# A change to a kernel

A Trainium2 kernel in raw Bass. Each change is traced through the code before it is run; then its result is given, and at the end why.

## The inputs

From the reference program:

~~~python
kernel_name = 'mk_conv_seq_d4_conv_nhwc256_r4_f5834a'
~~~

The reference program's inputs, by name, type and shape:

~~~text
x: float32 [32, 56, 56, 64]
L1_conv_w1: float32 [1, 1, 64, 128]
L1_conv_b1: float32 [128]
L1_conv_g1: float32 [128]
L1_conv_be1: float32 [128]
L1_conv_m1: float32 [128]
L1_conv_v1: float32 [128]
L1_conv_w2: float32 [3, 3, 4, 128]
L1_conv_b2: float32 [128]
L1_conv_g2: float32 [128]
L1_conv_be2: float32 [128]
L1_conv_m2: float32 [128]
L1_conv_v2: float32 [128]
L1_conv_w3: float32 [1, 1, 128, 64]
L1_conv_b3: float32 [64]
L2_conv_mask_matrix: float32 [64, 64, 64]
L2_conv_norm1_w: float32 [64]
L2_conv_norm1_b: float32 [64]
L2_conv_qkv_w: float32 [192, 64]
L2_conv_qkv_b: float32 [192]
L2_conv_rpb_table: float32 [225, 8]
L2_conv_proj_w: float32 [64, 64]
L2_conv_proj_b: float32 [64]
L2_conv_norm2_w: float32 [64]
L2_conv_norm2_b: float32 [64]
L2_conv_fc1_w: float32 [256, 64]
L2_conv_fc1_b: float32 [256]
L2_conv_fc2_w: float32 [64, 256]
L2_conv_fc2_b: float32 [64]
L3_conv_ln1_g: float32 [64]
L3_conv_ln1_b: float32 [64]
L3_conv_dw_w: float32 [3, 3, 1, 64]
L3_conv_dw_b: float32 [64]
L3_conv_dwln_g: float32 [64]
L3_conv_dwln_b: float32 [64]
L3_conv_off_w: float32 [64, 288]
L3_conv_off_b: float32 [288]
L3_conv_mask_w: float32 [64, 144]
L3_conv_mask_b: float32 [144]
L3_conv_inproj_w: float32 [64, 64]
L3_conv_inproj_b: float32 [64]
L3_conv_outproj_w: float32 [64, 64]
L3_conv_outproj_b: float32 [64]
L3_conv_ln2_g: float32 [64]
L3_conv_ln2_b: float32 [64]
L3_conv_fc1_w: float32 [64, 256]
L3_conv_fc1_b: float32 [256]
L3_conv_fc2_w: float32 [256, 64]
L3_conv_fc2_b: float32 [64]
~~~

## The kernel

This version passes the check below. Parts that the changes do not touch are left out, as marked.

~~~python
from contextlib import ExitStack
import numpy as np
import concourse.bass as bass
from concourse import mybir
F32 = mybir.dt.float32
BF16 = mybir.dt.bfloat16
ALU = mybir.AluOpType
ACT = mybir.ActivationFunctionType
AX = mybir.AxisListType
B, HW, C = 32, 56, 64
T = HW * HW
ROWS = 8
CH = HW // ROWS
N = ROWS * HW
TP = 112
TILES = T // TP
TPC = N // TP
WIN = 8
NW = HW // WIN
HEADS, HD = 8, 8
G, KP = 16, 9
UNITS = G * KP
PAIRS = UNITS // 2
OBLK = UNITS * 2 // 32
FBLK = -(-UNITS // 32)
PPB = 16
WROWS = 32
LEAD = 8
CYC = 128
PASSES = 64 // WROWS
EPS = {"epsb": 1e-3, "eps2": 1e-5, "eps3": 1e-6}
PAD = HW + 2
XR = 68
_COLS = [
# ... lines 35 to 44 left out
COL = {}
# ... lines 46 to 49 left out
NCOL = _at
def build(nc, x, consts, coords, selb, out):
    with ExitStack() as ctx:
        def sb(name, shape, dt=F32):
            return ctx.enter_context(nc.sbuf_tensor(name, shape, dt))
        psum = ctx.enter_context(nc.psum_tensor("psum", [128, 8, 512], F32))
        sems = {}
        def S(name):
            if name not in sems:
                sems[name] = ctx.enter_context(nc.semaphore("s_" + name))
            return sems[name]
        K = sb("consts_sb", [128, NCOL])
        SELB = sb("selb_sb", [96, 8 * 3 * 128], BF16)
        def k(name, rows=128, lo=0, n=None, row0=0):
            at, size = COL[name]
            return K[row0:row0 + rows, at + lo:at + (size if n is None else lo + n)]
        ident = k("ident")
        xN = sb("xN", [TP, TILES, C])
        shared = sb("shared", [128, T])
        xT = shared[0:C, :]
        T2 = shared[:, 0:FBLK * N].rearrange("p (f n) -> p f n", f=FBLK)
        y0T = sb("y0T", [C, T])
        y2T = y0T
        h1p = sb("h1p", [128, PAD, PAD])
        xinP = sb("xinP", [C, PAD, PAD])
        imgF = sb("imgF", [128, C, CYC])
        imgW = sb("imgW", [128, C, WROWS])
        bnp = sb("bnp", [128, 9])
        g64 = sb("g64", [C, 3 * 64 + 4])
# ... lines 79 to 81 left out
        y2a = sb("y2a", [C, N])
        y2c = sb("y2c", [C, N])
        y3c = y2a
# ... lines 85 to 95 left out
        def take(n, rows=128):
            area[0] += n
            return work[0:rows, area[0] - n:area[0]]
# ... lines 99 to 103 left out
        orest = take(2 * N, 96).rearrange("p (b n) -> p b n", b=2)
        mX = take(TPC * FBLK * 128, TP).rearrange("p (t r) -> p t r", t=TPC)
        area[0] = 0
        aX, hX = (take(2 * N).rearrange("p (b n) -> p b n", b=2) for _ in range(2))
        aY, hY, prod = (take(4 * N).rearrange("p (b s n) -> p b s n", b=2, s=2) for _ in range(3))
        st = sb("st", [128, 6, 8])
        oS = sb("oS", [128, 64])
        oS2 = sb("oS2", [128, 64])
        gl = sb("gl", [128, 2, N])
        xin = sb("xin", [C, N])
        x1c = sb("x1c", [XR, N])
        ohi = sb("ohi", [96, 2, N], BF16)
        omid = sb("omid", [96, 2, N], BF16)
        O3 = sb("O3", [96, OBLK, N], BF16)
        orng = sb("orng", [32, 2 * OBLK])
        over = sb("over", [32, 2 * OBLK + 1])
        omax = sb("omax", [1, 1])
        npass = sb("npass", [1, 1], mybir.dt.int32)
        mst = sb("mst", [TP, 3, TPC * G])
        maskE = sb("maskE", [128, FBLK, N])
        ycol = sb("ycol", [128, 1])
        oN = sb("oN", [TP, TPC, C])
        def bank(b, rows=128, n=N, row0=0, at=0):
            return psum[row0:row0 + rows, b, at:at + n]
        def pair_of(b):
            return psum[:, b:b + 2, 0:N]
        def winview(ap, order):
            if order == "window":
                return ap.rearrange("p (w r c) -> p w r c", w=NW, r=ROWS)
            return ap.rearrange("p (r w c) -> p w r c", w=NW, r=ROWS)
        def bc(ap, shape):
            return ap.broadcast_to(shape)
        x_dram = x.rearrange("b (t p) c -> b p t c", p=TP)
        out_dram = out.rearrange("b (t p) c -> b p t c", p=TP)
        def pair(P):
            return [(2 * P + s) // KP for s in (0, 1)], P // 8, P // PPB
        last_pair = [min(PPB * (f + 1), PAIRS) - 1 for f in range(FBLK)]
        held = {}
        def wait_apart(eng, sem, value):
            if id(eng) not in held:
                held[id(eng)] = eng.alloc_register("awaited")
            eng.reg_add(held[id(eng)], value, 0)
            eng.wait_ge(S("consts"), 32)
            eng.wait_ge(sem, held[id(eng)])
        block = ctx.enter_context(nc.Block())
        @block.sync
        def _(sp):
            sp.dma_start(K[:], consts).then_inc(S("consts"), 16)
            sp.dma_start(SELB[:], selb).then_inc(S("consts"), 16)
            with sp.Fori(0, B) as i:
                sp.wait_ge(S("gram"), i)
                sp.dma_start(xN[:], x_dram[i]).then_inc(S("xN"), 16)
                with sp.Fori(0, CH) as t:
                    c = i * CH + t
# ... lines 158 to 163 left out
        def _(pe):
            mm = nc.tensor.matmul
            def ln(name, src, c1):
                mm(bank(0, C), k("center", C), src, start=True, stop=True).then_inc(S(name + "_cen"), 1)
                wait_apart(pe, S(name + "_sq"), c1)
                mm(bank(1, C), k("mean", C), sq[:], start=True, stop=True).then_inc(S(name + "_var"), 1)
            def mlp(name, src, w1, w2, c1):
                wait_apart(pe, S(name + "_in"), c1)
                mm(bank(2), k(w1, C, 0, 128), src, start=True, stop=True)
                mm(bank(3), k(w1, C, 128, 128), src, start=True, stop=True).then_inc(S(name + "_h"), 1)
                pe.wait_ge(S(name + "_gelu"), c1)
                mm(bank(4, C), k(w2, 128, 0, 64), gl[:, 0, :], start=True, stop=False)
                mm(bank(4, C), k(w2, 128, 64, 64), gl[:, 1, :], start=False, stop=True).then_inc(S(name + "_out"), 1)
            pe.wait_ge(S("consts"), 32)
            passes = pe.alloc_register("passes_pe")
            pe.reg_mov(passes, 0)
            with pe.Fori(0, B) as i:
# ... lines 181 to 196 left out
                with pe.Fori(0, CH) as t:
                    c = i * CH + t
                    pe.wait_ge(S("h1"), c)
                    mm(bank(0), attnT[:], xT[:, bass.ds(t * N, N)], start=True, stop=True).then_inc(S("y0_ps"), 1)
                    pe.wait_ge(S("y0"), c + 1)
                    mm(bank(1), k("w1", C), y0T[:, bass.ds(t * N, N)], start=True, stop=True).then_inc(S("h1_ps"), 1)
                wait_apart(pe, S("h1"), i * CH + CH)
                with pe.Fori(0, CH) as t:
# ... lines 205 to 213 left out
                    pe.wait_ge(S("h2"), c1)
                    mm(bank(3, C), k("w3"), h2c[:], start=True, stop=True).then_inc(S("y1_ps"), 1)
                    wait_apart(pe, S("y1"), c1)
                    ln("n1", y1c[:], c1)
# ... lines 218 to 227 left out
                    pe.wait_ge(S("xf"), c1)
                    mm(bank(0), k("wq"), XS, start=True, stop=True).then_inc(S("qk_ps"), 1)
                    mm(bank(1), k("wk"), XS, start=True, stop=True).then_inc(S("qk_ps"), 1)
                    pe.wait_ge(S("q"), c1)
                    for w in range(NW):
# ... lines 233 to 247 left out
                        for br in range(2):
                            for hp in range(4):
                                m = mm(bank(7, 64, 16, 64 * br, 16 * hp),
                                       pT[:, 128 * hp + 64 * br:128 * hp + 64 * br + 64],
                                       vS[:, 64 * br + 16 * hp:64 * br + 16 * hp + 16],
                                       start=(hp == 0), stop=(hp == 3), skip_group_check=True)
                        m.then_inc(S("o_ps"), 1)
                        pe.wait_ge(S("o"), cw + 1)
                        m = mm(bank(2, 64, 64, 0, 64 * w), oS2[:], k("idft"), start=(w == 0), stop=(w == NW - 1),
                               skip_group_check=True)
                    m.then_inc(S("oT_ps"), 1)
                    wait_apart(pe, S("oT"), c1)
                    mm(bank(3, C), k("proj", C), oT, start=True, stop=True).then_inc(S("proj_ps"), 1)
                    pe.wait_ge(S("y2a"), c1)
                    ln("n2", y2a[:], c1)
                    mlp("m2", ln_out[:], "fc1", "fc2", c1)
                    pe.wait_ge(S("y2"), c1)
                    ln("l1", y2c[:], c1)
                    wait_apart(pe, S("xin"), c1)
                    for r in range(ROWS):
                        for half in (0, 64):
                            m = mm(bank(5, HW, C, half, C * r), xin[:, HW * r:HW * r + HW], k("inw", C),
                                   start=(r == 0), stop=(r == ROWS - 1), skip_group_check=True)
                    m.then_inc(S("img_ps"), 1)
                wait_apart(pe, S("xinP"), i * CH + CH)
                with pe.Fori(0, CH) as t:
                    c = i * CH + t
                    c1 = c + 1
                    pe.wait_ge(S("oN"), c)
                    for tap in range(9):
                        m = mm(bank(2), k("dw", C, 128 * tap, 128),
                               xinP[:, bass.ds(t * ROWS + tap // 3, ROWS), tap % 3:tap % 3 + HW],
                               start=(tap == 0), stop=(tap == 8))
                    m.then_inc(S("dw_ps"), 1)
                    pe.wait_ge(S("dw"), c1)
                    ln("dl", dwc[:], c1)
                    pe.wait_ge(S("x1"), c1)
                    wait_apart(pe, S("coords"), 16 * c + 16)
                    for u in range(TPC):
                        m = mm(bank(2 + u // 2, TP, UNITS, 0, UNITS * (u % 2)), x1c[:, TP * u:TP * u + TP],
                               k("mask", XR), start=(u % 2 == 0), stop=(u % 2 == 1), skip_group_check=True)
                    m.then_inc(S("logits_ps"), 1)
                    for b in range(OBLK):
                        if b >= 2:
                            pe.wait_ge(S("orest"), c * OBLK + b - 1)
                        m = mm(bank(b % 2, 96), k("off", XR, 96 * b, 96), x1c[:], start=True, stop=True)
                        m.then_inc(S("off_ps"), 1)
                    wait_apart(pe, S("over"), c1)
                    mm(bank(7, 1, 32), over[:, 2 * OBLK:2 * OBLK + 1], k("ident", 32, 0, 32), start=True,
                       stop=True).then_inc(S("logits"), 1)
                    for f in range(FBLK):
                        pe.wait_ge(S("mX"), c1)
                        if f >= 2:
                            wait_apart(pe, S("maskE"), c * FBLK + f - 1)
                        for u in range(TPC):
                            m = nc.tensor.transpose(bank(4 + f % 2, 128, TP, 0, TP * u),
                                                    mX[:, u, 128 * f:128 * f + 128], k("ident", TP, 0, TP))
                        m.then_inc(S("mask_ps"), 1)
                    pe.wait_ge(S("osplit"), c * OBLK + OBLK)
                    pe.wait_ge(S("maskE"), c * FBLK + FBLK)
                    wait_apart(pe, S("npass"), c1)
                    todo = pe.value_load(npass[0:1, 0:1], min_val=1, max_val=PASSES)
                    with pe.Fori(0, todo) as h:
                        n = pe.snap(passes, min_val=0, max_val=PASSES * B * CH)
                        for P in range(PAIRS + 3):
                            if P < PAIRS:
                                pe.wait_ge(S("abs"), n * PAIRS + P)
                                gs, ob, f = pair(P)
                                for kind in range(3):
                                    lo = ((P % 8) * 3 + kind) * 128
                                    m = mm(bank(kind), SELB[:, lo:lo + 128], O3[:, ob, :], start=True, stop=True)
                                m.then_inc(S("spread"), 1)
                            if P >= 3:
                                R = P - 3
                                f = R // PPB
                                pe.wait_ge(S("prod"), n * PAIRS + R + 1)
                                if R % PPB == 0 and f >= 2:
                                    pe.wait_ge(S("T2"), n * FBLK + f - 1)
                                for s in (0, 1):
                                    unit = 2 * R + s - 32 * f
                                    q, kk = unit % 4, unit // 4
                                    ks = (4 if f == FBLK - 1 else 8)
                                    m = mm(bank(5 + f % 2, 32, N, 32 * q), k("sumy", 128, 28 - 4 * kk, 32),
                                           prod[:, R % 2, s, :], start=(kk == 0), stop=(kk == ks - 1),
                                           tile_position=(0, 32 * q), skip_group_check=True)
                                m.then_inc(S("sumyd"), 1)
                            if 1 <= P <= PAIRS:
                                Q = P - 1
                                gs, ob, f = pair(Q)
                                if Q == 0:
                                    pe.wait_ge(S("imgW"), n + 1)
                                pe.wait_ge(S("hat"), n * PAIRS + Q + 1)
                                pe.wait_ge(S("prod"), n * PAIRS + Q)
                                for s in (0, 1):
                                    m = mm(bank(3 + s), imgW[64 * s:64 * s + HW, 4 * gs[s]:4 * gs[s] + 4, :],
                                           hX[64 * s:64 * s + HW, Q % 2, :], start=True, stop=True)
                                m.then_inc(S("sumx"), 1)
                        pe.wait_ge(S("T2"), n * FBLK + FBLK)
                        for f in range(FBLK):
                            m = mm(bank(7, C), k("outw", 128, 64 * f, 64), T2[:, f, :], start=(f == 0),
                                   stop=(f == FBLK - 1))
                        m.then_inc(S("y3_ps"), 1)
                        pe.reg_add(passes, passes, 1)
                    pe.wait_ge(S("y3"), pe.snap(passes, min_val=1, max_val=PASSES * B * CH))
                    ln("l2", y3c[:], c1)
                    mlp("m3", ln_out[:], "f1", "f2", c1)
                    wait_apart(pe, S("y4"), c1)
                    for u in range(TPC):
                        m = nc.tensor.transpose(bank(0, TP, C, 0, C * u), y4c[:, TP * u:TP * u + TP], k("ident", C, 0, C))
                    m.then_inc(S("oN_ps"), 1)
        @block.scalar
        def _(act):
            fn = nc.scalar.activation
            def ln(name, eps, c1):
                act.wait_ge(S(name + "_cen"), c1)
                fn(xc[:], bank(0, C), ACT.Copy)
                fn(sq[:], bank(0, C), ACT.Square).then_inc(S(name + "_sq"), 1)
                act.wait_ge(S(name + "_var"), c1)
                fn(std[:], bank(1, C), ACT.Sqrt, bias=k(eps, C)).then_inc(S(name + "_sd"), 1)
            def gelu(name, b1, c1):
                act.wait_ge(S(name + "_h"), c1)
                for j in range(2):
                    m = fn(gl[:, j, :], bank(2 + j), ACT.Gelu, bias=k(b1, 128, j, 1))
                m.then_inc(S(name + "_gelu"), 1)
# ... lines 372 to 377 left out
            with act.Fori(0, B) as i:
# ... lines 379 to 411 left out
                with act.Fori(0, CH) as t:
                    c = i * CH + t
                    c1 = c + 1
                    act.wait_ge(S("dw_ps"), c1)
                    fn(dwc[:], bank(2, C), ACT.Identity, bias=k("dwb", C)).then_inc(S("dw"), 1)
                    ln("dl", "eps3", c1)
                    act.wait_ge(S("dl_n"), c1)
                    fn(x1c[0:64, :], xn[:], ACT.Gelu, bias=k("dwbeta", C)).then_inc(S("x1"), 1)
                    for b in range(OBLK):
                        act.wait_ge(S("off_ps"), c * OBLK + b + 1)
                        if b >= 2:
                            act.wait_ge(S("osplit"), c * OBLK + b - 1)
                        fn(O3[0:32, b, :], bank(b % 2, 32), ACT.Copy)
                        fn(ohi[:, b % 2, :], bank(b % 2, 96), ACT.Copy).then_inc(S("ohi"), 1)
                    act.wait_ge(S("mshift"), c1)
                    fn(eN, lg, ACT.Exp).then_inc(S("mexp"), 1)
                    for f in range(FBLK):
                        act.wait_ge(S("mask_ps"), c * FBLK + f + 1)
                        fn(maskE[:, f, :], bank(4 + f % 2), ACT.Copy).then_inc(S("maskE"), 1)
                    wait_apart(act, S("npass"), c1)
                    todo = act.value_load(npass[0:1, 0:1], min_val=1, max_val=PASSES)
                    with act.Fori(0, todo) as h:
                        n = act.snap(passes, min_val=0, max_val=PASSES * B * CH)
                        act.wait_ge(S("imgW"), n + 1)
                        for P in range(PAIRS):
                            act.wait_ge(S("spread"), n * PAIRS + P + 1)
                            if P >= 2:
                                act.wait_ge(S("hat"), n * PAIRS + P - 1)
                            fn(aX[:, P % 2, :], bank(0), ACT.Abs, bias=k("xneg"))
                            fn(aY[:, P % 2], pair_of(1), ACT.Abs, bias=ycol[:]).then_inc(S("abs"), 1)
                        act.reg_add(passes, passes, 1)
                    ln("l2", "eps3", c1)
                    gelu("m3", "f1b", c1)
        @block.vector
        def _(dve):
            v = nc.vector
            def ln(name, gamma, c1):
                dve.wait_ge(S(name + "_sd"), c1)
                v.reciprocal(rstd[:], std[:]).then_inc(S(name + "_r"), 1)
                dve.wait_ge(S(name + "_r"), c1)
                v.scalar_tensor_tensor(xn[:], xc[:], k(gamma, C), rstd[:], ALU.mult, ALU.mult) \
                    .then_inc(S(name + "_n"), 1)
            dve.wait_ge(S("consts"), 32)
            for j in range(2):
                b_, g_, be_, m_, v_ = (k("bn", 128, 5 * j + q, 1) for q in range(5))
                dve.wait_ge(S("bnsd"), j + 1)
                v.reciprocal(bnp[:, 6 + j:7 + j], bnp[:, 4 + j:5 + j]).then_inc(S("bnt"), 1)
                v.tensor_tensor(bnp[:, 8:9], b_, m_, ALU.subtract).then_inc(S("bnt"), 1)
                dve.wait_ge(S("bnt"), 2 * j + 2)
                v.tensor_tensor(bnp[:, 2 * j:2 * j + 1], bnp[:, 6 + j:7 + j], g_, ALU.mult).then_inc(S("bn"), 1)
                dve.wait_ge(S("bn"), 2 * j + 1)
                v.scalar_tensor_tensor(bnp[:, 2 * j + 1:2 * j + 2], bnp[:, 8:9], bnp[:, 2 * j:2 * j + 1], be_,
                                       ALU.mult, ALU.add).then_inc(S("bn"), 1)
                dve.wait_ge(S("bn"), 2 * j + 2)
            dve.wait_ge(S("cleared"), 5)
            passes = dve.alloc_register("passes_dve")
            dve.reg_mov(passes, 0)
            with dve.Fori(0, B) as i:
                dve.wait_ge(S("gram"), i + 1)
                v.tensor_reduce(g64[:, 192:193], bank(0, C, C), AX.X, ALU.max).then_inc(S("gmx"), 1)
                dve.wait_ge(S("gmx"), i + 1)
                v.tensor_scalar(g64[:, 193:194], g64[:, 192:193], -C ** -0.5, None, ALU.mult).then_inc(S("gmax"), 1)
                dve.wait_ge(S("gexp"), i + 1)
                v.reciprocal(g64[:, 195:196], g64[:, 194:195]).then_inc(S("grec"), 1)
                dve.wait_ge(S("grec"), i + 1)
                v.scalar_tensor_tensor(g64[:, 128:192], g64[:, 0:64], g64[:, 195:196], k("ident", C, 0, C),
                                       ALU.mult, ALU.add).then_inc(S("attn"), 1)
                dve.wait_ge(S("attnT_ps"), i + 1)
                v.tensor_copy(attnT[:, 0:C], bank(3, C, C)).then_inc(S("attnT"), 1)
                with dve.Fori(0, CH) as t:
# ... lines 482 to 490 left out
                    v.tensor_scalar(winview(XS[0:64, :], "window"), winview(xn[:], "raster"), k("n1b", C), None,
                                    ALU.add).then_inc(S("xs"), 1)
                    dve.wait_ge(S("xw_ps"), c1)
                    v.tensor_copy(xwN, bank(2, 64)).then_inc(S("xw"), 1)
                    dve.wait_ge(S("qk_ps"), 2 * c + 1)
                    v.tensor_scalar(qS, bank(0), k("bq"), HD ** -0.5, ALU.add, ALU.mult).then_inc(S("q"), 1)
                    for w in range(NW):
                        cw = c * NW + w
                        dve.wait_ge(S("score_ps"), cw + 1)
                        v.tensor_tensor(sS, bank(4, 128, 512), k("rel"), ALU.add).then_inc(S("biased"), 1)
                        dve.wait_ge(S("v_ps"), cw + 1)
                        v.tensor_tensor(vS[:], bank(5, 128, 128), k("vmask"), ALU.mult).then_inc(S("v"), 1)
                        dve.wait_ge(S("biased"), cw + 1)
                        s3 = sS.rearrange("p (h m) -> p h m", h=HEADS)
# ... lines 505 to 521 left out
                        v.tensor_tensor(oS[:].rearrange("p (h d) -> p h d", h=HEADS),
                                        bank(7, 128, 64).rearrange("p (h d) -> p h d", h=HEADS),
                                        bc(st[:, 5, :].rearrange("p (h o) -> p h o", o=1), (128, 8, 8)),
                                        ALU.mult).then_inc(S("on"), 1)
                        dve.wait_ge(S("on"), cw + 1)
                        v.tensor_tensor(oS2[:], oS[:], k("bv"), ALU.add).then_inc(S("o"), 1)
                    dve.wait_ge(S("oT_ps"), c1)
                    v.tensor_copy(winview(oT, "raster"), winview(bank(2, 64), "window")).then_inc(S("oT"), 1)
                    dve.wait_ge(S("proj_ps"), c1)
                    v.scalar_tensor_tensor(y2a[:], bank(3, C), k("projb", C), y1c[:], ALU.add, ALU.add) \
                        .then_inc(S("y2a"), 1)
                    ln("n2", "n2w", c1)
                    dve.wait_ge(S("n2_n"), c1)
                    v.tensor_scalar(ln_out[:], xn[:], k("n2b", C), None, ALU.add).then_inc(S("m2_in"), 1)
                    dve.wait_ge(S("m2_out"), c1)
                    v.scalar_tensor_tensor(y2c[:], bank(4, C), k("fc2b", C), y2a[:], ALU.add, ALU.add) \
                        .then_inc(S("y2"), 1)
                    ln("l1", "l1g", c1)
                    dve.wait_ge(S("l1_n"), c1)
                    v.tensor_scalar(xin[:], xn[:], k("l1b", C), None, ALU.add).then_inc(S("xin"), 1)
                    dve.wait_ge(S("img_ps"), c1)
                    inb = bc(k("inb").rearrange("p (o c) -> p o c", o=1), (128, ROWS, C))
# ... lines 544 to 549 left out
                with dve.Fori(0, CH) as t:
# ... lines 551 to 566 left out
                    for b in range(OBLK + 1):
                        if b < OBLK:
                            dve.wait_ge(S("ohi"), c * OBLK + b + 1)
                            v.tensor_reduce(orng[:, b:b + 1], bank(b % 2, 32), AX.X, ALU.max)
                            v.tensor_reduce(orng[:, OBLK + b:OBLK + b + 1], bank(b % 2, 32), AX.X, ALU.min)
                            v.tensor_tensor(orest[:, b % 2, :], bank(b % 2, 96), ohi[:, b % 2, :], ALU.subtract) \
                                .then_inc(S("orest"), 1)
                        if b >= 1:
                            b1 = b - 1
                            dve.wait_ge(S("omid"), c * OBLK + b1 + 1)
                            v.tensor_copy(O3[32:64, b1, :], omid[32:64, b1 % 2, :])
                            v.tensor_tensor(O3[64:96, b1, :], orest[64:96, b1 % 2, :], omid[64:96, b1 % 2, :],
                                            ALU.subtract).then_inc(S("osplit"), 1)
                    dve.wait_ge(S("osplit"), c * OBLK + OBLK)
                    at = COL["rowhi"][0]
                    v.tensor_scalar(over[:, 0:OBLK], orng[:, 0:OBLK], K[0:32, bass.ds(t + at, 1)],
                                    k("isrow", 32, 0, 1), ALU.subtract, ALU.mult)
                    v.tensor_scalar(over[:, OBLK:2 * OBLK], orng[:, OBLK:2 * OBLK], K[0:32, bass.ds(t + at + CH, 1)],
                                    k("isrow", 32, 1, 1), ALU.subtract, ALU.mult).then_inc(S("over2"), 1)
                    dve.wait_ge(S("over2"), c1)
                    v.tensor_reduce(over[:, 2 * OBLK:2 * OBLK + 1], over[:, 0:2 * OBLK], AX.X, ALU.max) \
# ... lines 588 to 590 left out
                    dve.wait_ge(S("omax"), c1)
                    v.tensor_scalar(npass[:], omax[:], 0.0, 1.0, ALU.is_gt, ALU.add).then_inc(S("npass"), 1)
                    dve.wait_ge(S("mexp"), c1)
                    e3 = eN.rearrange("p t (g q) -> p (t g) q", q=KP)
                    v.tensor_reduce(mst[:, 1, :], e3, AX.X, ALU.add).then_inc(S("msum"), 1)
                    dve.wait_ge(S("msum"), c1)
                    v.reciprocal(mst[:, 2, :], mst[:, 1, :]).then_inc(S("mrec"), 1)
                    dve.wait_ge(S("mrec"), c1)
                    v.tensor_tensor(mN.rearrange("p t (g q) -> p (t g) q", q=KP), e3,
                                    bc(mst[:, 2, :].rearrange("p (g o) -> p g o", o=1), (TP, TPC * G, KP)),
                                    ALU.mult).then_inc(S("mN"), 1)
                    dve.wait_ge(S("mN"), c1)
                    v.memset(mX[:, :, 128 * (FBLK - 1):].rearrange("p t (q r) -> p t q r", q=4)[:, :, :, 16:32], 0.0)
                    for f in range(FBLK):
                        ks = min(8, (UNITS - 32 * f) // 4)
                        for q in range(4):
                            dst = mX[:, :, 128 * f + 32 * q:128 * f + 32 * q + 4 * ks] \
                                .rearrange("p t (k c) -> p t k c", c=4)
                            src = mN[:, :, 32 * f:32 * f + 4 * ks].rearrange("p t (k c) -> p t k c", c=4)[:, :, :, q:q + 1]
                            m = v.tensor_copy(dst, bc(src, (TP, TPC, ks, 4)))
                    m.then_inc(S("mX"), 1)
                    v.tensor_scalar(y3c[:], y2T[:, bass.ds(t * N, N)], k("outb", C), None, ALU.add) \
                        .then_inc(S("y3i"), 1)
                    wait_apart(dve, S("npass"), c1)
                    todo = dve.value_load(npass[0:1, 0:1], min_val=1, max_val=PASSES)
                    with dve.Fori(0, todo) as h:
                        n = dve.snap(passes, min_val=0, max_val=PASSES * B * CH)
                        for P in range(PAIRS + 5):
                            if P < PAIRS:
                                dve.wait_ge(S("abs"), n * PAIRS + P + 1)
                                if P >= 2:
                                    dve.wait_ge(S("sumx"), n * PAIRS + P - 1)
                                    dve.wait_ge(S("prod"), n * PAIRS + P - 1)
                                v.tensor_scalar(hX[:, P % 2, :], aX[:, P % 2, :], 1.0, 1.0, ALU.min, ALU.subtract)
                                v.tensor_scalar(hY[:, P % 2], aY[:, P % 2], 1.0, 1.0, ALU.min, ALU.subtract) \
                                    .then_inc(S("hat"), 1)
                            if 1 <= P <= PAIRS:
                                Q = P - 1
                                dve.wait_ge(S("sumx"), n * PAIRS + Q + 1)
                                dve.wait_ge(S("hat"), n * PAIRS + Q + 1)
                                if Q >= 2:
                                    dve.wait_ge(S("sumyd"), n * PAIRS + Q - 1)
                                v.tensor_tensor(prod[:, Q % 2], pair_of(3), hY[:, Q % 2], ALU.mult) \
                                    .then_inc(S("prod"), 1)
                            if P - 5 in last_pair:
                                f = last_pair.index(P - 5)
                                dve.wait_ge(S("sumyd"), n * PAIRS + last_pair[f] + 1)
                                v.tensor_tensor(T2[:, f, :], bank(5 + f % 2), maskE[:, f, :], ALU.mult) \
                                    .then_inc(S("T2"), 1)
                        dve.wait_ge(S("y3_ps"), n + 1)
                        dve.wait_ge(S("y3i"), c1)
                        dve.wait_ge(S("y3"), n)
                        v.tensor_tensor(y3c[:], bank(7, C), y3c[:], ALU.add).then_inc(S("y3"), 1)
                        dve.reg_add(passes, passes, 1)
                    ln("l2", "l2g", c1)
                    dve.wait_ge(S("l2_n"), c1)
                    v.tensor_scalar(ln_out[:], xn[:], k("l2b", C), None, ALU.add).then_inc(S("m3_in"), 1)
                    dve.wait_ge(S("m3_out"), c1)
                    v.scalar_tensor_tensor(y4c[:], bank(4, C), k("f2b", C), y3c[:], ALU.add, ALU.add) \
                        .then_inc(S("y4"), 1)
                    dve.wait_ge(S("oN_ps"), c1)
                    dve.wait_ge(S("stored"), 16 * c)
                    v.tensor_copy(oN[:].rearrange("p t c -> p (t c)"), bank(0, TP, TPC * C)).then_inc(S("oN"), 1)
        @block.gpsimd
        def _(pool):
            g = nc.gpsimd
            g.memset(h1p[:], 0.0).then_inc(S("cleared"), 1)
            g.memset(xinP[:], 0.0).then_inc(S("cleared"), 1)
            g.memset(imgF[:], 0.0).then_inc(S("cleared"), 1)
            g.memset(attnT[:], 0.0).then_inc(S("cleared"), 1)
            g.memset(imgW[:], 0.0).then_inc(S("cleared"), 1)
            pool.wait_ge(S("cleared"), 5)
            pool.wait_ge(S("consts"), 32)
            passes = pool.alloc_register("passes_pool")
            pool.reg_mov(passes, 0)
            with pool.Fori(0, B) as i:
                with pool.Fori(0, CH) as t:
# ... lines 668 to 670 left out
                    for w in range(NW):
                        cw = c * NW + w
                        pool.wait_ge(S("score_ps"), cw)
                        g.tensor_tensor(kexp.rearrange("p (h m) -> p h m", h=HEADS),
                                        bc(kS[:, 64 * w:64 * w + 64].rearrange("p (o m) -> p o m", o=1), (128, 8, 64)),
                                        bc(k("hmask").rearrange("p (h o) -> p h o", o=1), (128, 8, 64)),
                                        ALU.mult).then_inc(S("kexp"), 1)
                    wait_apart(pool, S("y2"), c1)
                    g.tensor_copy(y2T[:, bass.ds(t * N, N)], y2c[:]).then_inc(S("y2T"), 1)
                    wait_apart(pool, S("xin"), c1)
                    g.tensor_copy(xinP[:, bass.ds(t * ROWS + 1, ROWS), 1:1 + HW],
                                  xin[:].rearrange("p (r c) -> p r c", c=HW)).then_inc(S("xinP"), 1)
                with pool.Fori(0, CH) as t:
                    c = i * CH + t
                    c1 = c + 1
                    for b in range(OBLK):
                        wait_apart(pool, S("orest"), c * OBLK + b + 1)
                        if b >= 2:
                            wait_apart(pool, S("osplit"), c * OBLK + b - 1)
                        g.tensor_copy(omid[:, b % 2, :], orest[:, b % 2, :]).then_inc(S("omid"), 1)
                    wait_apart(pool, S("npass"), c1)
                    todo = pool.value_load(npass[0:1, 0:1], min_val=1, max_val=PASSES)
                    with pool.Fori(0, todo) as h:
# ... lines 694 to 696 left out
                        g.tensor_copy(ycol[:], K[:, bass.ds(COL["yneg"][0] + t + h * (WROWS // 8), 1)])
                        g.tensor_copy(imgW[:], imgF[:, :, bass.ds(t * ROWS + h * WROWS, WROWS)]).then_inc(S("imgW"), 1)
                        pool.reg_add(passes, passes, 1)
def kernel(**inp):
# ... lines 701 to 707 left out
    W = np.zeros((128, NCOL), f)
    def put(name, val, row0=0, lo=0):
        at, size = COL[name]
        val = val.reshape(val.shape[0], -1)
        W[row0:row0 + val.shape[0], at + lo:at + lo + val.shape[1]] = val
# ... lines 713 to 757 left out
    dw = np.zeros((64, 9, 128), f)
# ... lines 759 to 776 left out
    for u in range(UNITS):
        fb, q, kk = u // 32, u % 4, (u % 32) // 4
        ow[32 * q + 4 * kk:32 * q + 4 * kk + 4, fb] = a["L3_conv_outproj_w"][4 * (u // KP):4 * (u // KP) + 4]
    put("outw", ow)
    put("f1", a["L3_conv_fc1_w"])
    put("f1b", a["L3_conv_fc1_b"].reshape(2, 128).T)
    put("f2", a["L3_conv_fc2_w"].reshape(2, 128, 64).transpose(1, 0, 2))
    for n, e in EPS.items():
        put(n, np.full((128, 1), e, f))
    first = ROWS * np.arange(CH) - LEAD
    put("rowhi", np.broadcast_to(np.concatenate([first + WROWS - 1, first]).astype(f), (32, 2 * CH)))
    put("isrow", np.array([[j % 2, -(j % 2)] for j in range(32)], f))
    p = np.arange(128)
    sy = np.zeros((128, 60), f)
    sy[p, 28 + p // WROWS] = 1
    put("sumy", sy)
    put("xneg", -(p % 64).astype(f)[:, None])
    put("yneg", -((8 * np.arange(CH + WROWS // 8)[None] + (p % WROWS)[:, None] - LEAD) % 64).astype(f))
    coords = np.stack([np.tile(np.arange(HW), HW), np.repeat(np.arange(HW), HW), np.ones(T), np.ones(T)]).astype(f)
    sel = np.zeros((3, 32, 8, 3, 128), f)
    for j in range(8):
        sel[:, 4 * j, j, 0, 0:64] = 1
        sel[:, 4 * j + 2, j, 0, 64:128] = 1
        sel[:, 4 * j + 1, j, 1] = 1
        sel[:, 4 * j + 3, j, 2] = 1
    sel = sel.reshape(96, -1).astype(ml_dtypes.bfloat16)
    arrays = {"x_in": np.ascontiguousarray(a["x"].reshape(B, T, C)), "consts_in": W, "coords_in": coords,
              "sel_in": sel}
    nc = bacc.Bacc("TRN2", target_bir_lowering=False, num_devices=1)
    args = [nc.dram_tensor(n, v.shape, mb.dt.from_np(v.dtype), kind="ExternalInput").ap() for n, v in arrays.items()]
    o = nc.dram_tensor("out_0", (B, T, C), mb.dt.float32, kind="ExternalOutput").ap()
    build(nc, *args, o)
    r = run(nc, [arrays], core_ids=[0])
    return r.results[0]["out_0"].reshape(B, HW, HW, C)
~~~

## The check

Each version is built for the chip and then run in the instruction-level simulator with its race detector on. The run must end, and the outputs must be finite and agree with the reference within bounds. A version can fail by a data race, a semaphore race, a deadlock, NaN or inf, wrong values, a read of memory that it has not written, or a refusal by the build. The simulator fills memory that was never written with NaN and refuses most reads of bytes that still belong to an earlier tile.

## Change 1, to the kernel above

~~~diff
--- before.py
+++ after.py
@@ -59,7 +59,7 @@
                 sems[name] = ctx.enter_context(nc.semaphore("s_" + name))
             return sems[name]
         K = sb("consts_sb", [128, NCOL])
-        SELB = sb("selb_sb", [96, 8 * 3 * 128], BF16)
+        SELB = sb("selb_sb", [128, 8 * 3 * 128], BF16)
         def k(name, rows=128, lo=0, n=None, row0=0):
             at, size = COL[name]
             return K[row0:row0 + rows, at + lo:at + (size if n is None else lo + n)]
@@ -114,7 +114,7 @@
         x1c = sb("x1c", [XR, N])
         ohi = sb("ohi", [96, 2, N], BF16)
         omid = sb("omid", [96, 2, N], BF16)
-        O3 = sb("O3", [96, OBLK, N], BF16)
+        O3 = sb("O3", [128, OBLK, N], BF16)
         orng = sb("orng", [32, 2 * OBLK])
         over = sb("over", [32, 2 * OBLK + 1])
         omax = sb("omax", [1, 1])
@@ -142,7 +142,7 @@
         def wait_apart(eng, sem, value):
             if id(eng) not in held:
                 held[id(eng)] = eng.alloc_register("awaited")
-            eng.reg_add(held[id(eng)], value, 0)
+            eng.reg_add(held[id(eng)], value - 1, 1)
             eng.wait_ge(S("consts"), 32)
             eng.wait_ge(sem, held[id(eng)])
         block = ctx.enter_context(nc.Block())
@@ -258,10 +258,10 @@
                     m.then_inc(S("oT_ps"), 1)
                     wait_apart(pe, S("oT"), c1)
                     mm(bank(3, C), k("proj", C), oT, start=True, stop=True).then_inc(S("proj_ps"), 1)
-                    pe.wait_ge(S("y2a"), c1)
+                    wait_apart(pe, S("y2a"), c1)
                     ln("n2", y2a[:], c1)
                     mlp("m2", ln_out[:], "fc1", "fc2", c1)
-                    pe.wait_ge(S("y2"), c1)
+                    wait_apart(pe, S("y2"), c1)
                     ln("l1", y2c[:], c1)
                     wait_apart(pe, S("xin"), c1)
                     for r in range(ROWS):
@@ -279,7 +279,7 @@
                                xinP[:, bass.ds(t * ROWS + tap // 3, ROWS), tap % 3:tap % 3 + HW],
                                start=(tap == 0), stop=(tap == 8))
                     m.then_inc(S("dw_ps"), 1)
-                    pe.wait_ge(S("dw"), c1)
+                    wait_apart(pe, S("dw"), c1)
                     ln("dl", dwc[:], c1)
                     pe.wait_ge(S("x1"), c1)
                     wait_apart(pe, S("coords"), 16 * c + 16)
@@ -309,7 +309,7 @@
                     todo = pe.value_load(npass[0:1, 0:1], min_val=1, max_val=PASSES)
                     with pe.Fori(0, todo) as h:
                         n = pe.snap(passes, min_val=0, max_val=PASSES * B * CH)
-                        for P in range(PAIRS + 3):
+                        for P in range(PAIRS + 4):
                             if P < PAIRS:
                                 pe.wait_ge(S("abs"), n * PAIRS + P)
                                 gs, ob, f = pair(P)
@@ -317,38 +317,39 @@
                                     lo = ((P % 8) * 3 + kind) * 128
                                     m = mm(bank(kind), SELB[:, lo:lo + 128], O3[:, ob, :], start=True, stop=True)
                                 m.then_inc(S("spread"), 1)
-                            if P >= 3:
-                                R = P - 3
+                            if P >= 4:
+                                R = P - 4
                                 f = R // PPB
                                 pe.wait_ge(S("prod"), n * PAIRS + R + 1)
-                                if R % PPB == 0 and f >= 2:
-                                    pe.wait_ge(S("T2"), n * FBLK + f - 1)
+                                if R % PPB == 0 and f >= 1:
+                                    pe.wait_ge(S("T2"), n * FBLK + f)
                                 for s in (0, 1):
                                     unit = 2 * R + s - 32 * f
                                     q, kk = unit % 4, unit // 4
                                     ks = (4 if f == FBLK - 1 else 8)
-                                    m = mm(bank(5 + f % 2, 32, N, 32 * q), k("sumy", 128, 28 - 4 * kk, 32),
+                                    m = mm(bank(7, 32, N, 32 * q), k("sumy", 128, 28 - 4 * kk, 32),
                                            prod[:, R % 2, s, :], start=(kk == 0), stop=(kk == ks - 1),
                                            tile_position=(0, 32 * q), skip_group_check=True)
                                 m.then_inc(S("sumyd"), 1)
-                            if 1 <= P <= PAIRS:
-                                Q = P - 1
+                            if 2 <= P < PAIRS + 2:
+                                Q = P - 2
                                 gs, ob, f = pair(Q)
                                 if Q == 0:
                                     pe.wait_ge(S("imgW"), n + 1)
                                 pe.wait_ge(S("hat"), n * PAIRS + Q + 1)
-                                pe.wait_ge(S("prod"), n * PAIRS + Q)
+                                if Q >= 2:
+                                    pe.wait_ge(S("prod"), n * PAIRS + Q - 1)
                                 for s in (0, 1):
-                                    m = mm(bank(3 + s), imgW[64 * s:64 * s + HW, 4 * gs[s]:4 * gs[s] + 4, :],
-                                           hX[64 * s:64 * s + HW, Q % 2, :], start=True, stop=True)
+                                    m = mm(bank(3 + 2 * (Q % 2) + s), imgW[64 * s:64 * s + 64, 4 * gs[s]:4 * gs[s] + 4, :],
+                                           hX[64 * s:64 * s + 64, Q % 2, :], start=True, stop=True)
                                 m.then_inc(S("sumx"), 1)
                         pe.wait_ge(S("T2"), n * FBLK + FBLK)
                         for f in range(FBLK):
-                            m = mm(bank(7, C), k("outw", 128, 64 * f, 64), T2[:, f, :], start=(f == 0),
+                            m = mm(bank(0, C), k("outw", 128, 64 * f, 64), T2[:, f, :], start=(f == 0),
                                    stop=(f == FBLK - 1))
                         m.then_inc(S("y3_ps"), 1)
                         pe.reg_add(passes, passes, 1)
-                    pe.wait_ge(S("y3"), pe.snap(passes, min_val=1, max_val=PASSES * B * CH))
+                    wait_apart(pe, S("y3"), pe.snap(passes, min_val=1, max_val=PASSES * B * CH))
                     ln("l2", y3c[:], c1)
                     mlp("m3", ln_out[:], "f1", "f2", c1)
                     wait_apart(pe, S("y4"), c1)
@@ -463,7 +464,8 @@
                 v.scalar_tensor_tensor(bnp[:, 2 * j + 1:2 * j + 2], bnp[:, 8:9], bnp[:, 2 * j:2 * j + 1], be_,
                                        ALU.mult, ALU.add).then_inc(S("bn"), 1)
                 dve.wait_ge(S("bn"), 2 * j + 2)
-            dve.wait_ge(S("cleared"), 5)
+            v.memset(O3[96:128], 0.0).then_inc(S("cleared"), 1)
+            dve.wait_ge(S("cleared"), 6)
             passes = dve.alloc_register("passes_dve")
             dve.reg_mov(passes, 0)
             with dve.Fori(0, B) as i:
@@ -615,32 +617,30 @@
                     todo = dve.value_load(npass[0:1, 0:1], min_val=1, max_val=PASSES)
                     with dve.Fori(0, todo) as h:
                         n = dve.snap(passes, min_val=0, max_val=PASSES * B * CH)
-                        for P in range(PAIRS + 5):
+                        for P in range(PAIRS + 4):
+                            if 2 <= P < PAIRS + 2:
+                                Q = P - 2
+                                dve.wait_ge(S("sumx"), n * PAIRS + Q + 1)
+                                if Q >= 2:
+                                    dve.wait_ge(S("sumyd"), n * PAIRS + Q - 1)
+                                v.tensor_tensor(prod[:, Q % 2], pair_of(3 + 2 * (Q % 2)), hY[:, Q % 2], ALU.mult) \
+                                    .then_inc(S("prod"), 1)
                             if P < PAIRS:
                                 dve.wait_ge(S("abs"), n * PAIRS + P + 1)
                                 if P >= 2:
-                                    dve.wait_ge(S("sumx"), n * PAIRS + P - 1)
                                     dve.wait_ge(S("prod"), n * PAIRS + P - 1)
                                 v.tensor_scalar(hX[:, P % 2, :], aX[:, P % 2, :], 1.0, 1.0, ALU.min, ALU.subtract)
                                 v.tensor_scalar(hY[:, P % 2], aY[:, P % 2], 1.0, 1.0, ALU.min, ALU.subtract) \
                                     .then_inc(S("hat"), 1)
-                            if 1 <= P <= PAIRS:
-                                Q = P - 1
-                                dve.wait_ge(S("sumx"), n * PAIRS + Q + 1)
-                                dve.wait_ge(S("hat"), n * PAIRS + Q + 1)
-                                if Q >= 2:
-                                    dve.wait_ge(S("sumyd"), n * PAIRS + Q - 1)
-                                v.tensor_tensor(prod[:, Q % 2], pair_of(3), hY[:, Q % 2], ALU.mult) \
-                                    .then_inc(S("prod"), 1)
-                            if P - 5 in last_pair:
-                                f = last_pair.index(P - 5)
+                            if P - 4 in last_pair:
+                                f = last_pair.index(P - 4)
                                 dve.wait_ge(S("sumyd"), n * PAIRS + last_pair[f] + 1)
-                                v.tensor_tensor(T2[:, f, :], bank(5 + f % 2), maskE[:, f, :], ALU.mult) \
+                                v.tensor_tensor(T2[:, f, :], bank(7), maskE[:, f, :], ALU.mult) \
                                     .then_inc(S("T2"), 1)
                         dve.wait_ge(S("y3_ps"), n + 1)
                         dve.wait_ge(S("y3i"), c1)
                         dve.wait_ge(S("y3"), n)
-                        v.tensor_tensor(y3c[:], bank(7, C), y3c[:], ALU.add).then_inc(S("y3"), 1)
+                        v.tensor_tensor(y3c[:], bank(0, C), y3c[:], ALU.add).then_inc(S("y3"), 1)
                         dve.reg_add(passes, passes, 1)
                     ln("l2", "l2g", c1)
                     dve.wait_ge(S("l2_n"), c1)
@@ -793,13 +793,13 @@
     put("xneg", -(p % 64).astype(f)[:, None])
     put("yneg", -((8 * np.arange(CH + WROWS // 8)[None] + (p % WROWS)[:, None] - LEAD) % 64).astype(f))
     coords = np.stack([np.tile(np.arange(HW), HW), np.repeat(np.arange(HW), HW), np.ones(T), np.ones(T)]).astype(f)
-    sel = np.zeros((3, 32, 8, 3, 128), f)
+    sel = np.zeros((4, 32, 8, 3, 128), f)
     for j in range(8):
-        sel[:, 4 * j, j, 0, 0:64] = 1
-        sel[:, 4 * j + 2, j, 0, 64:128] = 1
-        sel[:, 4 * j + 1, j, 1] = 1
-        sel[:, 4 * j + 3, j, 2] = 1
-    sel = sel.reshape(96, -1).astype(ml_dtypes.bfloat16)
+        sel[0:3, 4 * j, j, 0, 0:64] = 1
+        sel[0:3, 4 * j + 2, j, 0, 64:128] = 1
+        sel[0:3, 4 * j + 1, j, 1] = 1
+        sel[0:3, 4 * j + 3, j, 2] = 1
+    sel = sel.reshape(128, -1).astype(ml_dtypes.bfloat16)
     arrays = {"x_in": np.ascontiguousarray(a["x"].reshape(B, T, C)), "consts_in": W, "coords_in": coords,
               "sel_in": sel}
     nc = bacc.Bacc("TRN2", target_bir_lowering=False, num_devices=1)
~~~

### Trace

1. Hunks in the diff's order:
   - `SELB` and `O3` grow from 96 to 128 partitions.
   - `wait_apart` computes `value - 1` plus 1.
   - PE waits on `y2a`, `y2`, `dw` and `y3` become `wait_apart`.
   - The PE pair loop runs to `PAIRS + 4`. sumx lags by 2 and uses banks 3+4 or 5+6 by parity, with K 64 instead of 56. sumy lags by 4 and uses bank 7. The outw product moves from bank 7 to bank 0.
   - DVE gains `v.memset(O3[96:128], 0.0)`, which increments `cleared`, and its wait rises from 5 to 6.
   - The DVE pair loop moves prod ahead of hat at lag 2, drops the `hat` wait and a `sumx` wait, and moves T2 to lag 4 on bank 7. y3 reads bank 0.
   - Host `sel` gets a fourth 32-row block of zeros.

2. `wait_apart`: `reg_add(reg, value - 1, 1)` yields `value`. For c1 = 1 it is 0 + 1. The smallest printed values are 1 (for example `c * OBLK + b - 1` at b = 2), so nothing printed goes negative. For `y3` the snap has min 1. Thresholds are unchanged, so this closes.

3. Operands. `sel` reshaped to 128 rows has 8·3·128 = 3072 columns, matching `SELB`. Rows 96..127 are zero. `O3[96:128]` is cleared once; the printed writers of `O3` are ACT on 0:32 and DVE on 32:64 and 64:96, so the zeros persist. The spread matmul has K = 128 on both operands. PE reads `O3` only after `osplit`, which DVE increments after `dve.wait_ge(S("cleared"), 6)`. The new rows are therefore written before they are read.

4. K = 64 in sumx reads `imgW` rows 56..63 and 120..127. `imgF` and `imgW` are memset in full, and the img matmuls fill 56 rows from each half. The lines that write `imgF` (544 to 549) are left out. `hX` has all 128 rows because `aX` takes all of `bank(0)`. Nothing printed puts NaN there.

5. Pair loop with PAIRS = 72, FBLK = 5, `last_pair` = [15, 31, 47, 63, 71]. Can it deadlock?
   - P = 0, 1: PE spreads; ACT does abs 0, 1; DVE does hat 0, 1.
   - P = 2: PE's sumx 0 needs hat ≥ 1; DVE's prod 0 needs sumx ≥ 1; hat 2 then needs prod ≥ 1, just issued.
   - P = 19: PE issues spread 19, sumy R = 15 (needs prod 16, made at DVE P = 17), sumx 17. DVE does prod 17 (sumx 18, sumyd 16), hat 19 (abs 20), then T2 f = 0 (sumyd 16).
   - P = 20: PE's R = 16 has f = 1 and waits T2 ≥ 1, supplied at DVE P = 19.
   - P = 68: R = 64 waits T2 ≥ 4, supplied at DVE P = 67.
   - P = 75: R = 71 completes; DVE's T2 f = 4 follows.

   No cycle.

6. Removed waits. `prod` reads `hY` written by an earlier DVE instruction, and the Trainium skill's VectorE page says the DRAIN does not make a same-engine read-after-write safe. Is `hat` still ordered? PE's sumx Q waits `hat` ≥ Q+1, and DVE waits `sumx` ≥ Q+1 before prod Q. The chain through PE replaces the direct wait. `hX` reuse at P is covered by that same `sumx` ≥ P-1 wait earlier in the trip. `hY` reuse is covered by `prod` ≥ P-1.

7. PSUM within a pass. sumx Q reuses a bank pair after `prod` ≥ Q-1. At Q = 0 and 1, bank 3's logits and banks 4 and 5's mask transposes were consumed before `mX` and `maskE` reached the counts PE waited for. Bank 7 changes f only after T2 of the preceding f, and the four quadrants each start at kk = 0. Outw into bank 0 comes after T2, which follows hat 71, hence abs 71, so ACT has finished reading bank 0.

8. PSUM between passes. DVE now reads `bank(0, C)` for y3 after `y3_ps`. If `todo` is 2, PE's next trip begins with `pe.wait_ge(S("abs"), n * PAIRS + P)` at P = 0, a count the previous pass already reached. It then writes `bank(0)` with spread 0. What orders that after the y3 read? The `y3` wait stands outside the `h` loop; `imgW` and `hat` are first waited for at P = 2. Nothing orders them, so a second pass gives a bank 0 race. With `todo` = 1 the later `wait_apart(pe, S("y3"), ...)` closes it. `npass` depends on `omax` > 0, and the offset weights are not shown, so this fault is conditional.

9. The `cleared` semaphore. Pool issues five memsets, each with `.then_inc(S("cleared"), 1)`, then `pool.wait_ge(S("cleared"), 5)`. DVE now adds a sixth increment on the same semaphore. Is DVE's increment held until Pool's wait has passed? Before the memset, DVE waits on `consts`, `bnsd`, `bnt` and `bn`; the visible ones come from DMA or DVE itself, and ACT's bn part (lines 372 to 377) is left out. No printed line makes DVE wait for Pool before its memset.

   Pool's threshold of 5 can thus be met by five Pool increments, or by four Pool increments plus DVE's one, while `imgW`'s memset is still running. The threshold was not raised to 6; only DVE's was.

10. Does Pool's in-order queue rescue this? Pool's wait exists to know that its own memsets finished. The GPSIMD page of the Trainium skill says consecutive Pool instructions are no barrier between the Q7 cores, and asks for a wait on completion. With count 5 ambiguous, completion of the fifth memset is not proven. The ambiguity arises at start-up, whatever the input data, before the first image.

11. Weighing. The deadlock, operand and removed-wait suspicions close by the lines above. Two faults remain: the `cleared` wait of 5 with six mutually unordered increments, reached on every run, and the bank 0 overlap, which needs a second pass. The first is met earlier and does not depend on the data. The forecast is a semaphore race on `cleared`; a bank 0 data race comes second, and a pass remains possible if the detector tolerates the mixed increments and every chunk takes one pass.

Verdict before the run: it fails with a semaphore race (chance of passing: 24 in 100).

### Result

The version failed with a semaphore race.

~~~text
SemaphoreRace: DVE (I-2567) increments semaphore 208:s_cleared from 5 to 6 and is not ordered after Pool (I-3705)'s wait for it >= 5, which can be met by Pool (I-3699) (incremented it to 1), Pool (I-3700) (incremented it to 2), Pool (I-3701) (incremented it to 3), Pool (I-3702) (incremented it to 4), Pool (I-3703) (incremented it to 5) and also by Pool (I-3699) (incremented it to 1), Pool (I-3700) (incremented it to 2), Pool (I-3701) (incremented it to 3), Pool (I-3702) (incremented it to 4) and this update: on hardware the wait may pass after either.
~~~

## Trying a fix

Step 9 found it: DVE's I-2567 can replace one of Pool's I-3699 to I-3703 in I-3705's count of 5. DVE's increment must follow those five; waiting before its memset needs no new semaphore. Step 8's unordered bank 0 reuse needs PE to await `y3`.

~~~diff
--- before.py
+++ after.py
@@ -310,4 +310,5 @@
                     with pe.Fori(0, todo) as h:
                         n = pe.snap(passes, min_val=0, max_val=PASSES * B * CH)
+                        pe.wait_ge(S("y3"), n)
                         for P in range(PAIRS + 4):
                             if P < PAIRS:
@@ -465,4 +466,5 @@
                                        ALU.mult, ALU.add).then_inc(S("bn"), 1)
                 dve.wait_ge(S("bn"), 2 * j + 2)
+            dve.wait_ge(S("cleared"), 5)
             v.memset(O3[96:128], 0.0).then_inc(S("cleared"), 1)
             dve.wait_ge(S("cleared"), 6)
~~~

DVE's sixth increment now follows the five that Pool's wait counts, so only those five can meet 5. PE's `y3` wait holds spread 0 until DVE has read bank 0; the previous trip's `y3_ps` lets DVE supply it, so no cycle forms. Each trip adds one increment, so count `n` is right. The remaining risk is the K = 64 product: left-out `imgF` writes may leave nonzero rows 56 to 63. A pass is likely. Chance of passing: 80 in 100.

The patched version passed the check.

The pass confirms that the `cleared` race is gone; the patched version was not run on a chip. DVE's added wait cures it, giving up the possible overlap of its memset with Pool's. "must follow those five" holds only while Pool waits for 5 on the shared semaphore: a Pool wait for 6 would count DVE's increment, and a semaphore of its own for that increment would leave Pool's wait as it was. The `y3` wait orders the bank 0 reuse, but no run tested it alone. The forecast's nonzero `imgF` rows were a guess at left-out lines.

## Why change 1 failed

For a wait for at least a count, an increment that it did not count is safe when it is ordered after the wait, or after the increments that the wait counted. The message names the missing order after the wait; the second way is the one that the patch uses. Before the change Pool alone raised `cleared` to 5, so nothing else could meet its wait.

In the printed code the chip is likely unharmed. An early pass could leave only `imgW`'s memset unfinished. Pool's later copy into `imgW` follows the `npass` wait, and DVE produces `npass` only after seeing all six. The left-out Pool lines are not covered by this, and nothing was run on a chip.

The trace in hindsight. Step 11's "six mutually unordered increments" says too much: Pool's five come in program order, as the message's counts show, and only DVE's is unordered with them. Step 9 decided the case. It rested partly on left-out ACT lines behind `bnsd`; the message settles that they give no order from Pool's wait to DVE's memset.

The bank 0 doubt of step 8 recounts correctly: on a second pass `abs` is already at `n * PAIRS`, so spread 0 is not ordered after the y3 read. The patched version closes it with `pe.wait_ge(S("y3"), n)`. The runs do not show whether the test takes two passes.

To carry over. When a change adds an increment to a semaphore whose increments are all 1, as here, check every existing wait on it for at least a count: the wait must count the new increment, or the increment must be ordered after that wait or after the increments that the wait counts. Raising one waiter's threshold settles this for that waiter alone.
